# DLRM feature interaction and three-layer top network over 512 samples

A Trainium2 kernel in raw Bass, and a series of changes to it. Each change is traced through the code, then its result is given.

The kernel turns 26 embedding rows and a dense vector per sample into `feats`, forms pairwise dot products tile by tile in four tiles of 128, and runs a three-layer network on them. Small tables are looked up by one-hot matmuls over a split into `high_sb` and `low_sb`; the other rows are gathered by indirect DMA and transposed on the tensor engine. `schedule` builds one list of steps that the tensor, scalar and vector engines each walk in order, doing their own part of each step, while the sync queue loads tables into three rotating slots. Counting semaphores order the engines, and each increment is attached to the instruction that produces the data. The Trainium skill's page on PSUM states that the scalar and vector queues are strict FIFO and that matmuls complete in program order, so a count on a later instruction also covers earlier ones of the same engine.

## The inputs

The reference program's inputs, by name, type and shape:

~~~text
r_dense_features: float32 [512, 128]
ids: int32 [512, 26]
tbl_0: float32 [1000, 128]
tbl_1: float32 [12500, 128]
tbl_2: float32 [1250, 128]
tbl_3: float32 [1000, 128]
tbl_4: float32 [12500, 128]
tbl_5: float32 [1250, 128]
tbl_6: float32 [1000, 128]
tbl_7: float32 [125000, 128]
tbl_8: float32 [12500, 128]
tbl_9: float32 [1250, 128]
tbl_10: float32 [1250, 128]
tbl_11: float32 [1250, 128]
tbl_12: float32 [1250, 128]
tbl_13: float32 [12500, 128]
tbl_14: float32 [1250, 128]
tbl_15: float32 [1250, 128]
tbl_16: float32 [12500, 128]
tbl_17: float32 [12500, 128]
tbl_18: float32 [1000, 128]
tbl_19: float32 [1250, 128]
tbl_20: float32 [12500, 128]
tbl_21: float32 [1000, 128]
tbl_22: float32 [1250, 128]
tbl_23: float32 [12500, 128]
tbl_24: float32 [1000, 128]
tbl_25: float32 [1250, 128]
W_top1: float32 [607, 512]
b_top1: float32 [512]
W_top2: float32 [512, 256]
b_top2: float32 [256]
W_top3: float32 [256, 1]
~~~

## The kernel

This version passes the check below.

~~~python
import numpy as np
import concourse.bass as bass
from concourse import mybir
from contextlib import ExitStack
FP32 = mybir.dt.float32
FP32R = mybir.dt.float32r
BF16 = mybir.dt.bfloat16
INT32 = mybir.dt.int32
UINT32 = mybir.dt.uint32
ACT = mybir.ActivationFunctionType
ALU = mybir.AluOpType
P = 128
B = 512
D = 128
TABLE_ROWS = [1000, 12500, 1250, 1000, 12500, 1250, 1000, 125000, 12500, 1250, 1250, 1250, 1250,
              12500, 1250, 1250, 12500, 12500, 1000, 1250, 12500, 1000, 1250, 12500, 1000, 1250]
TABLES = len(TABLE_ROWS)
N = TABLES + 1
NPAD = 32
H1, H2 = 512, 256
F1, F2 = H1 // P, H2 // P
PAIRS = N * (N - 1) // 2
TILES = B // P
QUADS = P // NPAD
LOOKUP_FROM = [0, 0, 0, 0, 0, 0, 2, 2]
LOOKUPS = len(LOOKUP_FROM)
EARLY_LOOKUPS = LOOKUP_FROM.count(0)
BY_SIZE = sorted(range(TABLES), key=lambda f: TABLE_ROWS[f])
LOOKED_UP = BY_SIZE[:LOOKUPS]
GATHERED = sorted(BY_SIZE[LOOKUPS:])
SLOT_FEATURES = [f + 1 for f in LOOKED_UP] + [0] + [f + 1 for f in GATHERED]
DENSE_SLOT = LOOKUPS
FILL = 4
HALF = (N - 1) // 2
VECS = HALF + 1
VEC_SLOTS = -(-VECS // QUADS)
def gathered_slots(tile):
    return range(sum(first <= tile for first in LOOKUP_FROM), N)
def turn_fills(tile):
    slots = gathered_slots(tile)
    n = -(-len(slots) // FILL)
    return [range(max(slots.start, N - FILL * (n - k)), N - FILL * (n - k - 1)) for k in range(n)]
GATHERS = [(tile, slot) for tile in range(TILES) for slot in gathered_slots(tile) if slot != DENSE_SLOT]
GROUPS = P // QUADS
BANK = 512
GRAM_BANKS = 3
TURN_BANKS = 3
EARLY_TURNS = [2, 2, 2]
ROUND_GROUPS = [[16, 16], [16, 16], [16, 16], [16, 8, 8]]
FIRST_ROUND = [sum(len(rounds) for rounds in ROUND_GROUPS[:tile]) for tile in range(TILES + 1)]
def round_groups(tile, r):
    start = sum(ROUND_GROUPS[tile][:r])
    return range(start, start + ROUND_GROUPS[tile][r])
CHUNKS = [-(-TABLE_ROWS[f] // P) for f in LOOKED_UP]
CHUNKS_MAX = max(CHUNKS)
CHUNK_BASE = [sum(CHUNKS[:u]) for u in range(LOOKUPS + 1)]
TABLE_BUFS = 3
ONEHOT_MAX = max(n * (B - first * P) for n, first in zip(CHUNKS, LOOKUP_FROM))
WARM = [4, 4, 4, 4, 6, 2, 6]
WARM_UPS = 24
ACT_QUADS = 1
ACT_CHUNKS = 1
def dve_chunks(u):
    n = CHUNKS[u] - ACT_CHUNKS
    return [range(0, n // 2), range(n // 2, n)]
def chunk_rows(u, c):
    full = CHUNKS[u] - 1
    return P if c < full else TABLE_ROWS[LOOKED_UP[u]] - full * P
def chunk_row_ids():
    p = np.arange(P)
    columns = [p * (CHUNKS[u] - 1) + c if c < CHUNKS[u] - 1 else p + P * c
               for u in range(LOOKUPS) for c in range(CHUNKS[u])]
    return np.stack(columns, axis=1).astype(np.float32)
def pair_row(a, b):
    a, b = min(a, b), max(a, b)
    return D + a * N - a * (a + 1) // 2 + (b - a - 1)
def interaction_rows():
    rows = np.full((P, VEC_SLOTS), D + PAIRS + D)
    for t in range(VECS):
        for m in range(N):
            n = t if t < HALF and t < m <= t + HALF else t + HALF
            if m != n and m != t and (t < HALF or m < HALF):
                rows[(t % QUADS) * NPAD + m, t // QUADS] = pair_row(SLOT_FEATURES[n], SLOT_FEATURES[m])
    return rows
def schedule():
    steps = [("prepare", 0), ("prepare", 1)]
    def turns(tile, first, last):
        steps.extend(("turn", tile, k) for k in range(len(turn_fills(tile)))[first:last])
    for k in range(max(EARLY_LOOKUPS, len(turn_fills(0)))):
        if k < EARLY_LOOKUPS:
            steps.append(("lookup", k))
            if k + 2 < EARLY_LOOKUPS:
                steps.append(("prepare", k + 2))
        turns(0, k, k + 1)
    late = list(range(EARLY_LOOKUPS, LOOKUPS))
    steps += [("prepare", u) for u in late[:1]]
    def late_lookup():
        if late:
            u = late.pop(0)
            steps.append(("lookup", u))
            if late:
                steps.append(("prepare", u + 1))
    def grams(tile, first, last):
        steps.extend(("gram", tile, r) for r in range(len(ROUND_GROUPS[tile]))[first:last])
    def warm(count):
        steps.append(("warm", sum(kind == "gram" for kind, *_ in steps), count))
    warm(WARM[0])
    grams(0, 0, 1)
    turns(1, 0, 1)
    grams(0, 1, None)
    turns(1, 1, 2)
    warm(WARM[6])
    steps.append(("last_place", 0))
    late_lookup()
    turns(1, 2, None)
    for tile in range(1, TILES - 1):
        late_lookup()
        warm(WARM[1])
        grams(tile, 0, 1)
        turns(tile + 1, 0, 1)
        steps += [("layer1", tile - 1), ("relu1", tile - 1)]
        turns(tile + 1, 1, 2)
        grams(tile, 1, None)
        steps += [("last_place", tile), ("layer2", tile - 1)]
        turns(tile + 1, 2, 3)
        steps.append(("relu2", tile - 1))
        late_lookup()
        if tile == TILES - 2:
            warm(WARM[2])
            steps += [("layer1", tile), ("relu1", tile)]
        turns(tile + 1, 3, 4)
        steps += [("layer3", tile - 1), ("copy_y", tile - 1)]
        turns(tile + 1, 4, None)
    tile = TILES - 1
    warm(WARM[3])
    grams(tile, 0, 1)
    steps += [("layer2", tile - 1), ("relu2", tile - 1)]
    grams(tile, 1, 2)
    steps += [("layer3", tile - 1), ("copy_y", tile - 1)]
    grams(tile, 2, None)
    warm(WARM[4])
    steps += [("last_place", tile), ("layer1", tile), ("relu1", tile)]
    warm(WARM[5])
    steps += [("layer2", tile), ("relu2", tile), ("layer3", tile), ("copy_y", tile)]
    return steps
def dlrm_tower(nc, dense, ids, lookup_ids, row_ids, tables, w1_pairs, w1_dense, w2, w3, b1, b2,
               ident, low_mask, out):
    ctx = ExitStack()
    with ctx:
        def sb(name, shape, dt=FP32):
            return ctx.enter_context(nc.sbuf_tensor(name, shape, dt))
        def pb(name, shape):
            return ctx.enter_context(nc.psum_tensor(name, shape, FP32))
        def sem(name):
            return ctx.enter_context(nc.semaphore(name))
        ids_sb = sb("ids_sb", [P, TILES, TABLES], INT32)
        dense_sb = sb("dense_sb", [P, TILES, D])
        rows_sb = sb("rows_sb", [P, len(GATHERS), D])
        table_sb = sb("table_sb", [P, TABLE_BUFS, CHUNKS_MAX, D])
        lookup_ids_sb = sb("lookup_ids_sb", [P, TABLE_BUFS, B], INT32)
        high_sb = sb("high_sb", [P, 2, CHUNKS_MAX, D], FP32R)
        low_sb = sb("low_sb", [P, 2, CHUNKS_MAX, D], FP32R)
        row_ids_sb = sb("row_ids_sb", [P, CHUNK_BASE[LOOKUPS]])
        onehot_sb = sb("onehot_sb", [P, 2, ONEHOT_MAX], FP32R)
        zeros_sb = sb("zeros_sb", [P, BANK], BF16)
        ident_sb = sb("ident_sb", [P, P])
        mask_sb = sb("mask_sb", [P, HALF], INT32)
        w1p_sb = sb("w1p_sb", [P, VEC_SLOTS, H1])
        w1d_sb = sb("w1d_sb", [P, 2, H1])
        w2_sb = sb("w2_sb", [P, F1, H2])
        w3_sb = sb("w3_sb", [P, F2])
        b1_sb = sb("b1_sb", [P, F1])
        b2_sb = sb("b2_sb", [P, F2])
        feats = sb("feats", [P, B, NPAD])
        vecs = sb("vecs", [P, 2, VECS, GROUPS])
        pairs = sb("pairs", [P, VEC_SLOTS, 2, P])
        h1_sb = sb("h1_sb", [P, F1, P])
        h2_sb = sb("h2_sb", [P, F2, P])
        y_sb = table_sb[0:1, 0, 0:B // D, :].rearrange("p c d -> p (c d)")
        turn_ps = [pb(f"turn_ps{i}", [P, FILL, P]) for i in range(TURN_BANKS)]
        gram_ps = [pb(f"gram_ps{i}", [P, BANK]) for i in range(GRAM_BANKS)]
        h1_ps = pb("h1_ps", [P, F1, P])
        tail_ps = pb("tail_ps", [P, BANK])
        h2_ps = tail_ps[:, 0:H2].rearrange("p (f b) -> p f b", f=F2)
        y_ps = tail_ps[0:1, H2:H2 + P]
        ids_loaded = sem("ids_loaded")
        ident_loaded = sem("ident_loaded")
        dense_loaded = sem("dense_loaded")
        mask_loaded = sem("mask_loaded")
        row_ids_loaded = sem("row_ids_loaded")
        lookup_ids_loaded = [sem(f"lookup_ids_loaded{u}") for u in range(LOOKUPS)]
        table_loaded = [sem(f"table_loaded{u}") for u in range(LOOKUPS)]
        w1p_loaded = sem("w1p_loaded")
        w1d_loaded = sem("w1d_loaded")
        w2_loaded = sem("w2_loaded")
        small_loaded = sem("small_loaded")
        rows_gathered = [[sem(f"rows_gathered{t}_{k}") for k in range(len(turn_fills(t)))]
                         for t in range(TILES)]
        high_split = sem("high_split")
        low_split = sem("low_split")
        distance_made = sem("distance_made")
        onehot_dve = sem("onehot_dve")
        onehot_act = sem("onehot_act")
        chunk_used = sem("chunk_used")
        slots_zeroed = sem("slots_zeroed")
        zeros_made = sem("zeros_made")
        w1d_summed = sem("w1d_summed")
        turned = sem("turned")
        copied_act = sem("copied_act")
        copied_dve = sem("copied_dve")
        gram_done = sem("gram_done")
        high_taken = sem("high_taken")
        low_taken = sem("low_taken")
        placed_act = sem("placed_act")
        placed_dve = sem("placed_dve")
        h1_done = sem("h1_done")
        h1_relu = sem("h1_relu")
        h2_done = sem("h2_done")
        h2_relu = sem("h2_relu")
        y_done = sem("y_done")
        y_copied = sem("y_copied")
        y_stored = sem("y_stored")
        def onehots(u, chunks):
            rows = B - LOOKUP_FROM[u] * P
            at = onehot_sb[:, u % 2, chunks[0] * rows:(chunks[-1] + 1) * rows]
            return at.rearrange("p (c b) -> p c b", b=rows)
        steps = schedule()
        fills = [step for step in steps if step[0] in ("lookup", "turn")]
        def copier(step):
            if step[0] == "lookup" or step[1] == 0:
                return "act"
            return "act" if step[2] % 2 else "dve"
        copied = {"act": copied_act, "dve": copied_dve}
        def copies(i, engine):
            return sum(copier(step) == engine for step in fills[:i])
        def wait_copied(engine, i):
            for name, copied_by in copied.items():
                if copies(i, name):
                    engine.wait_ge(copied_by, copies(i, name))
        def run(own):
            for kind, *args in steps:
                if kind in own:
                    own[kind](*args)
        def wait_filled(engine, i):
            if fills[i][0] == "lookup":
                engine.wait_ge(chunk_used, CHUNK_BASE[fills[i][1] + 1])
            else:
                engine.wait_ge(turned, sum(kind == "turn" for kind, *_ in fills[:i + 1]))
        block = ctx.enter_context(nc.Block())
        @block.sync
        def _(sp):
            def load_lookup(u):
                at, table, full = u % TABLE_BUFS, tables[LOOKED_UP[u]], CHUNKS[u] - 1
                if u >= TABLE_BUFS:
                    sp.wait_ge(onehot_act, ACT_CHUNKS * (u - TABLE_BUFS + 1))
                    sp.wait_ge(onehot_dve, 2 * (u - TABLE_BUFS + 1))
                    sp.wait_ge(low_split, u - TABLE_BUFS + 1)
                sp.dma_start(lookup_ids_sb[:, at, :], lookup_ids[u:u + 1, :].to_broadcast([P, B])).then_inc(
                    lookup_ids_loaded[u], 16)
                sp.dma_start(table_sb[:, at, 0:full, :], table[0:full * P, :].rearrange(
                    "(p c) d -> p c d", c=full)).then_inc(table_loaded[u], 16)
                sp.dma_start(table_sb[0:chunk_rows(u, full), at, full, :],
                             table[full * P:, :]).then_inc(table_loaded[u], 16)
            sp.dma_start(ids_sb[:, :, :], ids).then_inc(ids_loaded, 16)
            sp.dma_start(row_ids_sb[:, :], row_ids).then_inc(row_ids_loaded, 16)
            load_lookup(0)
            sp.dma_start(ident_sb[:, :], ident).then_inc(ident_loaded, 16)
            sp.dma_start(dense_sb[:, :, :], dense).then_inc(dense_loaded, 16)
            for u in range(1, TABLE_BUFS):
                load_lookup(u)
            sp.dma_start(mask_sb[:, :], low_mask).then_inc(mask_loaded, 16)
            sp.dma_start(w1d_sb[:, :, :], w1_dense).then_inc(w1d_loaded, 16)
            sp.dma_start(b1_sb[:, :], b1).then_inc(small_loaded, 16)
            sp.dma_start(b2_sb[:, :], b2).then_inc(small_loaded, 16)
            sp.dma_start(w3_sb[:, :], w3).then_inc(small_loaded, 16)
            for u in range(TABLE_BUFS, LOOKUPS):
                load_lookup(u)
            sp.dma_start(w1p_sb[:, :, :], w1_pairs).then_inc(w1p_loaded, 16)
            sp.dma_start(w2_sb[:, :, :], w2).then_inc(w2_loaded, 16)
            sp.wait_ge(y_copied, TILES)
            sp.dma_start(out, y_sb[:, :]).then_inc(y_stored, 16)
            sp.wait_ge(y_stored, 16)
        @block.gpsimd
        def _(pool):
            pool.wait_ge(ids_loaded, 16)
            for tile in range(TILES):
                for k, slots in enumerate(turn_fills(tile)):
                    for slot in slots:
                        if slot != DENSE_SLOT:
                            f = SLOT_FEATURES[slot] - 1
                            pool.indirect_dma_start(
                                out=rows_sb[:, GATHERS.index((tile, slot)), :], out_offset=None, in_=tables[f],
                                in_offset=bass.IndirectOffsetOnAxis(
                                    ids_sb[:, tile, f:f + 1].bitcast(UINT32), 0),
                            ).then_inc(rows_gathered[tile][k], 16)
        @block.tensor
        def _(pe):
            def next_bank(step):
                i = fills.index(step)
                if i >= TURN_BANKS:
                    engine = copier(fills[i - TURN_BANKS])
                    pe.wait_ge(copied[engine], copies(i - TURN_BANKS + 1, engine))
                return turn_ps[i % TURN_BANKS]
            def turn(tile, k):
                bank, slots = next_bank(("turn", tile, k)), turn_fills(tile)[k]
                if tile == 0 and k == 0:
                    pe.wait_ge(ident_loaded, 16)
                    pe.wait_ge(dense_loaded, 16)
                if gathers := sum(slot != DENSE_SLOT for slot in slots):
                    pe.wait_ge(rows_gathered[tile][k], 16 * gathers)
                for n, slot in enumerate(slots):
                    rows = dense_sb[:, tile, :] if slot == DENSE_SLOT else rows_sb[:, GATHERS.index((tile, slot)), :]
                    last = nc.tensor.transpose(bank[:, n, :], rows, ident_sb[:, :])
                last.then_inc(turned, 1)
            def lookup(u):
                cols = slice(LOOKUP_FROM[u] * P, B)
                bank = next_bank(("lookup", u))[:, :, :].rearrange("p n b -> p (n b)")[:, cols]
                pe.wait_ge(high_split, u + 1)
                pe.wait_ge(low_split, u + 1)
                for c in range(CHUNKS[u]):
                    for part, chunks in enumerate(dve_chunks(u)):
                        if c == chunks[0]:
                            pe.wait_ge(onehot_dve, 2 * u + part + 1)
                    if c >= CHUNKS[u] - ACT_CHUNKS:
                        pe.wait_ge(onehot_act, ACT_CHUNKS * (u + 1) - (CHUNKS[u] - 1 - c))
                    rows = chunk_rows(u, c)
                    picked = onehots(u, [c])[0:rows, 0, :]
                    nc.tensor.matmul(bank, high_sb[0:rows, u % 2, c, :], picked, start=c == 0, stop=False)
                    nc.tensor.matmul(bank, low_sb[0:rows, u % 2, c, :], picked,
                                     start=False, stop=c == CHUNKS[u] - 1).then_inc(chunk_used, 1)
            def gram_round(tile, r):
                i = FIRST_ROUND[tile] + r
                if i == 0:
                    pe.wait_ge(slots_zeroed, 1)
                if r == 0:
                    wait_copied(pe, 1 + fills.index(("turn", tile, len(turn_fills(tile)) - 1)))
                if i >= GRAM_BANKS:
                    pe.wait_ge(low_taken, i - GRAM_BANKS + 1)
                for n, g in enumerate(round_groups(tile, r)):
                    for q in range(QUADS):
                        b = tile * P + q * GROUPS + g
                        last = nc.tensor.matmul(
                            gram_ps[i % GRAM_BANKS][q * NPAD:(q + 1) * NPAD, n * N:(n + 1) * N],
                            feats[:, b, :], feats[:, b, 0:N], start=True, stop=True)
                last.then_inc(gram_done, 1)
            def layer1(tile):
                cols = slice(tile * P, (tile + 1) * P)
                if tile == 0:
                    pe.wait_ge(w1p_loaded, 16)
                    pe.wait_ge(w1d_summed, 1)
                else:
                    pe.wait_ge(h1_relu, F1 * tile)
                pe.wait_ge(placed_dve, FIRST_ROUND[tile + 1])
                pe.wait_ge(placed_act, FIRST_ROUND[tile + 1])
                for f in range(F1):
                    fs = slice(f * P, (f + 1) * P)
                    nc.tensor.matmul(h1_ps[:, f, :], w1d_sb[:, 0, fs], feats[:, cols, DENSE_SLOT],
                                     start=True, stop=False)
                    for s in range(VEC_SLOTS):
                        k = min(QUADS, VECS - s * QUADS) * NPAD
                        last = nc.tensor.matmul(h1_ps[:, f, :], w1p_sb[0:k, s, fs], pairs[0:k, s, tile % 2, :],
                                                start=False, stop=s == VEC_SLOTS - 1)
                last.then_inc(h1_done, 1)
            def layer2(tile):
                if tile == 0:
                    pe.wait_ge(w2_loaded, 16)
                else:
                    pe.wait_ge(h2_relu, tile)
                    pe.wait_ge(y_copied, tile)
                for c in range(F2):
                    for f in range(F1):
                        if c == 0:
                            pe.wait_ge(h1_relu, F1 * tile + f + 1)
                        last = nc.tensor.matmul(h2_ps[:, c, :], w2_sb[:, f, c * P:(c + 1) * P], h1_sb[:, f, :],
                                                start=f == 0, stop=f == F1 - 1)
                last.then_inc(h2_done, 1)
            def layer3(tile):
                pe.wait_ge(h2_relu, tile + 1)
                if tile == 0:
                    pe.wait_ge(small_loaded, 48)
                for c in range(F2):
                    last = nc.tensor.matmul(y_ps, w3_sb[:, c:c + 1], h2_sb[:, c, :],
                                            start=c == 0, stop=c == F2 - 1)
                last.then_inc(y_done, 1)
            def warm(rounds, count):
                if rounds >= GRAM_BANKS and count:
                    pe.wait_ge(low_taken, rounds - GRAM_BANKS + 1)
                for _ in range(count):
                    nc.tensor.matmul(gram_ps[rounds % GRAM_BANKS][:, :], zeros_sb[:, 0:P], zeros_sb[:, :],
                                     start=True, stop=True)
            pe.wait_ge(zeros_made, 1)
            for _ in range(WARM_UPS):
                nc.tensor.matmul(gram_ps[0][:, :], zeros_sb[:, 0:P], zeros_sb[:, :], start=True, stop=True)
            run({"lookup": lookup, "turn": turn, "gram": gram_round, "warm": warm,
                 "layer1": layer1, "layer2": layer2, "layer3": layer3})
        def copy_fill(copy, i):
            kind, which, *k = fills[i]
            if kind == "lookup":
                cols = slice(LOOKUP_FROM[which] * P, B)
                return copy(feats[:, cols, which], turn_ps[i % TURN_BANKS][:, :, :].rearrange("p n b -> p (n b)")[:, cols])
            slots = turn_fills(which)[k[0]]
            return copy(feats[:, which * P:(which + 1) * P, slots.start:slots.stop].rearrange("p b n -> p n b"),
                        turn_ps[i % TURN_BANKS][:, 0:len(slots), :])
        def gram_columns(tile, r, first, count):
            n = ROUND_GROUPS[tile][r]
            at = gram_ps[(FIRST_ROUND[tile] + r) % GRAM_BANKS][:, 0:n * N].rearrange("p (g c) -> p g c", c=N)
            return at[:, :, first:first + count]
        def vec_places(tile, r, last):
            groups = round_groups(tile, r)
            return vecs[:, tile % 2, 0:last, groups.start:groups.stop].rearrange("p t g -> p g t")
        def place(engine, copy, placed, tile, r, quads):
            engine.wait_ge(low_taken, FIRST_ROUND[tile] + r + 1)
            if r == 0 and tile >= 2:
                engine.wait_ge(h1_done, tile - 1)
            groups = round_groups(tile, r)
            for to in quads:
                slots = len(range(to, VECS, QUADS))
                for q in range(QUADS):
                    b = q * GROUPS
                    last = copy(pairs[to * NPAD:(to + 1) * NPAD, 0:slots, tile % 2, b + groups.start:b + groups.stop],
                                vecs[q * NPAD:(q + 1) * NPAD, tile % 2, to:VECS:QUADS, groups.start:groups.stop])
            last.then_inc(placed, 1)
        @block.scalar
        def _(act):
            def copy_out(*step):
                if copier(step) == "act":
                    i = fills.index(step)
                    wait_filled(act, i)
                    copy_fill(nc.scalar.copy, i).then_inc(copied_act, 1)
            def prepare(u):
                at, full, rest = u % TABLE_BUFS, CHUNKS[u] - 1, chunk_rows(u, CHUNKS[u] - 1)
                cols = slice(LOOKUP_FROM[u] * P, B)
                act.wait_ge(table_loaded[u], 32)
                if u >= 2:
                    act.wait_ge(chunk_used, CHUNK_BASE[u - 1])
                nc.scalar.copy(high_sb[:, u % 2, 0:full, :], table_sb[:, at, 0:full, :])
                nc.scalar.copy(high_sb[0:rest, u % 2, full, :], table_sb[0:rest, at, full, :]).then_inc(high_split, 1)
                if u == 0:
                    act.wait_ge(row_ids_loaded, 16)
                act.wait_ge(lookup_ids_loaded[u], 16)
                chunks = range(CHUNKS[u] - ACT_CHUNKS, CHUNKS[u])
                for c in chunks:
                    row = CHUNK_BASE[u] + c
                    nc.scalar.activation(onehots(u, [c])[:, 0, :], lookup_ids_sb[:, at, cols], ACT.Abs,
                                         bias=row_ids_sb[:, row:row + 1], scale=-1.0).then_inc(distance_made, 1)
                for s, c in enumerate(chunks):
                    act.wait_ge(distance_made, u * ACT_CHUNKS + s + 1)
                    picked = onehots(u, [c])[:, 0, :]
                    nc.scalar.activation(picked, picked.bitcast(FP32), ACT.Relu,
                                         bias=1.0, scale=-1.0).then_inc(onehot_act, 1)
            def take_high(tile, r):
                i = FIRST_ROUND[tile] + r
                act.wait_ge(gram_done, i + 1)
                if r == 0 and tile >= 2:
                    act.wait_ge(placed_dve, FIRST_ROUND[tile - 1])
                nc.scalar.copy(vec_places(tile, r, VECS), gram_columns(tile, r, HALF, VECS)).then_inc(high_taken, 1)
                if r > 0:
                    place_part(tile, r - 1)
            def place_part(tile, r):
                place(act, nc.scalar.copy, placed_act, tile, r, range(QUADS - ACT_QUADS, QUADS))
            def copy_y(tile):
                act.wait_ge(y_done, tile + 1)
                if tile == 0:
                    act.wait_ge(low_split, LOOKUPS)
                nc.scalar.copy(y_sb[:, tile * P:(tile + 1) * P], y_ps).then_inc(y_copied, 1)
            run({"prepare": prepare, "lookup": lambda u: copy_out("lookup", u),
                 "turn": lambda tile, k: copy_out("turn", tile, k), "gram": take_high,
                 "last_place": lambda tile: place_part(tile, len(ROUND_GROUPS[tile]) - 1), "copy_y": copy_y})
        @block.vector
        def _(dve):
            def copy_out(*step):
                if copier(step) == "dve":
                    i = fills.index(step)
                    wait_filled(dve, i)
                    copy_fill(nc.vector.tensor_copy, i).then_inc(copied_dve, 1)
            def prepare(u):
                at, full, rest = u % TABLE_BUFS, CHUNKS[u] - 1, chunk_rows(u, CHUNKS[u] - 1)
                cols = slice(LOOKUP_FROM[u] * P, B)
                if u >= 2:
                    dve.wait_ge(chunk_used, CHUNK_BASE[u - 1])
                dve.wait_ge(lookup_ids_loaded[u], 16)
                for part, chunks in enumerate(dve_chunks(u)):
                    for c in chunks:
                        row = CHUNK_BASE[u] + c
                        last = nc.vector.tensor_scalar(onehots(u, [c])[:, 0, :], lookup_ids_sb[:, at, cols],
                                                       row_ids_sb[:, row:row + 1], None, ALU.is_equal)
                    last.then_inc(onehot_dve, 1)
                    if part == 0:
                        dve.wait_ge(high_split, u + 1)
                        nc.vector.tensor_tensor(low_sb[:, u % 2, 0:full, :], table_sb[:, at, 0:full, :],
                                                high_sb[:, u % 2, 0:full, :].bitcast(FP32), ALU.subtract)
                        nc.vector.tensor_tensor(low_sb[0:rest, u % 2, full, :], table_sb[0:rest, at, full, :],
                                                high_sb[0:rest, u % 2, full, :].bitcast(FP32),
                                                ALU.subtract).then_inc(low_split, 1)
            def take_low(tile, r):
                i = FIRST_ROUND[tile] + r
                if i == 0:
                    dve.wait_ge(w1d_loaded, 16)
                    nc.vector.tensor_tensor(w1d_sb[:, 0, :], w1d_sb[:, 0, :], w1d_sb[:, 1, :],
                                            ALU.add).then_inc(w1d_summed, 1)
                    dve.wait_ge(mask_loaded, 16)
                dve.wait_ge(high_taken, i + 1)
                where = mask_sb[:, :].unsqueeze(1).to_broadcast([P, ROUND_GROUPS[tile][r], HALF])
                nc.vector.copy_predicated(vec_places(tile, r, HALF), where,
                                          gram_columns(tile, r, 0, HALF)).then_inc(low_taken, 1)
                place(dve, nc.vector.tensor_copy, placed_dve, tile, r, range(QUADS - ACT_QUADS))
            def relu1(tile):
                dve.wait_ge(h1_done, tile + 1)
                if tile == 0:
                    dve.wait_ge(small_loaded, 48)
                else:
                    dve.wait_ge(h2_done, tile)
                for f in range(F1):
                    nc.vector.tensor_scalar(h1_sb[:, f, :], h1_ps[:, f, :], b1_sb[:, f:f + 1], 0.0,
                                            ALU.add, ALU.max).then_inc(h1_relu, 1)
            def relu2(tile):
                dve.wait_ge(h2_done, tile + 1)
                if tile > 0:
                    dve.wait_ge(y_done, tile)
                for c in range(F2):
                    last = nc.vector.tensor_scalar(h2_sb[:, c, :], h2_ps[:, c, :], b2_sb[:, c:c + 1], 0.0,
                                                   ALU.add, ALU.max)
                last.then_inc(h2_relu, 1)
            nc.vector.memset(zeros_sb[:, :], 0.0).then_inc(zeros_made, 1)
            nc.vector.memset(feats[:, :, N:NPAD], 0.0).then_inc(slots_zeroed, 1)
            dve.wait_ge(row_ids_loaded, 16)
            run({"prepare": prepare, "lookup": lambda u: copy_out("lookup", u),
                 "turn": lambda tile, k: copy_out("turn", tile, k), "gram": take_low,
                 "relu1": relu1, "relu2": relu2})
def kernel(**inputs):
    import concourse.bacc as bacc
    from concourse.bass_utils import run_bass_kernel_spmd
    host = {name: np.asarray(a) for name, a in inputs.items()}
    w1 = host["W_top1"]
    w1_padded = np.concatenate([w1, np.zeros((1, H1), w1.dtype)])
    m = np.arange(P)[:, None] % NPAD
    t = np.arange(HALF)[None, :]
    split = lambda a, parts: np.ascontiguousarray(a.reshape(parts, P, -1).transpose(1, 0, 2))
    arrays = {
        "dense": split(host["r_dense_features"], TILES),
        "ids": split(host["ids"], TILES),
        "lookup_ids": np.ascontiguousarray(host["ids"][:, LOOKED_UP].T),
        "row_ids": chunk_row_ids(),
        "w1_pairs": w1_padded[interaction_rows()],
        "w1_dense": np.ascontiguousarray(np.stack([w1[:D], w1[D + PAIRS:]], axis=1)),
        "w2": split(host["W_top2"], F1),
        "w3": np.ascontiguousarray(host["W_top3"].reshape(F2, P).T),
        "b1": np.ascontiguousarray(host["b_top1"].reshape(F1, P).T),
        "b2": np.ascontiguousarray(host["b_top2"].reshape(F2, P).T),
        "ident": np.eye(P, dtype=np.float32),
        "low_mask": ((m > t) & (m <= t + HALF)).astype(np.int32),
    }
    for f in range(TABLES):
        arrays[f"tbl_{f}"] = np.ascontiguousarray(host[f"tbl_{f}"])
    nc = bacc.Bacc("TRN2", target_bir_lowering=False, num_devices=1)
    aps = {name: nc.dram_tensor(f"in_{name}", a.shape, mybir.dt.from_np(a.dtype), kind="ExternalInput").ap()
           for name, a in arrays.items()}
    out = nc.dram_tensor("y", (1, B), FP32, kind="ExternalOutput").ap()
    tables = [aps.pop(f"tbl_{f}") for f in range(TABLES)]
    dlrm_tower(nc, tables=tables, out=out, **aps)
    result = run_bass_kernel_spmd(nc, [{f"in_{name}": a for name, a in arrays.items()}], core_ids=[0])
    return result.results[0]["y"].reshape(B, 1)
~~~

## The check

Each version is built for the chip and then run in the instruction-level simulator with its race detector on. The run must end, and the outputs must be finite and agree with the reference within bounds. A version can fail by a data race (a PSUM bank conflict among them), a semaphore race, a deadlock, NaN or inf, wrong values, a read of memory that it has not written, or a refusal by the build. The simulator fills memory that was never written with NaN and refuses most reads of bytes that still belong to an earlier tile.

## Change 1, to the kernel above

~~~diff
--- before.py
+++ after.py
@@ -22,7 +22,7 @@
 PAIRS = N * (N - 1) // 2
 TILES = B // P
 QUADS = P // NPAD
-LOOKUP_FROM = [0, 0, 0, 0, 0, 0, 2, 2]
+LOOKUP_FROM = [0, 0, 0, 0, 0, 0, 2, 2, 2]
 LOOKUPS = len(LOOKUP_FROM)
 EARLY_LOOKUPS = LOOKUP_FROM.count(0)
 BY_SIZE = sorted(range(TABLES), key=lambda f: TABLE_ROWS[f])
@@ -56,8 +56,8 @@
 CHUNK_BASE = [sum(CHUNKS[:u]) for u in range(LOOKUPS + 1)]
 TABLE_BUFS = 3
 ONEHOT_MAX = max(n * (B - first * P) for n, first in zip(CHUNKS, LOOKUP_FROM))
-WARM = [4, 4, 4, 4, 6, 2, 6]
-WARM_UPS = 24
+WARM = [3, 4, 4, 4, 6, 2, 0]
+WARM_UPS = 18
 ACT_QUADS = 1
 ACT_CHUNKS = 1
 def dve_chunks(u):
@@ -83,23 +83,21 @@
                 rows[(t % QUADS) * NPAD + m, t // QUADS] = pair_row(SLOT_FEATURES[n], SLOT_FEATURES[m])
     return rows
 def schedule():
-    steps = [("prepare", 0), ("prepare", 1)]
+    steps = []
+    def prepare(u):
+        if u < LOOKUPS and u not in prepared:
+            prepared.append(u)
+            steps.append(("prepare", u))
+    prepared = []
+    prepare(0)
+    prepare(1)
     def turns(tile, first, last):
         steps.extend(("turn", tile, k) for k in range(len(turn_fills(tile)))[first:last])
     for k in range(max(EARLY_LOOKUPS, len(turn_fills(0)))):
         if k < EARLY_LOOKUPS:
             steps.append(("lookup", k))
-            if k + 2 < EARLY_LOOKUPS:
-                steps.append(("prepare", k + 2))
+            prepare(k + 2)
         turns(0, k, k + 1)
-    late = list(range(EARLY_LOOKUPS, LOOKUPS))
-    steps += [("prepare", u) for u in late[:1]]
-    def late_lookup():
-        if late:
-            u = late.pop(0)
-            steps.append(("lookup", u))
-            if late:
-                steps.append(("prepare", u + 1))
     def grams(tile, first, last):
         steps.extend(("gram", tile, r) for r in range(len(ROUND_GROUPS[tile]))[first:last])
     def warm(count):
@@ -111,10 +109,12 @@
     turns(1, 1, 2)
     warm(WARM[6])
     steps.append(("last_place", 0))
-    late_lookup()
+    late = list(range(EARLY_LOOKUPS, LOOKUPS))
+    if late:
+        steps.append(("lookup", late.pop(0)))
     turns(1, 2, None)
+    prepare(EARLY_LOOKUPS + 1)
     for tile in range(1, TILES - 1):
-        late_lookup()
         warm(WARM[1])
         grams(tile, 0, 1)
         turns(tile + 1, 0, 1)
@@ -122,15 +122,19 @@
         turns(tile + 1, 1, 2)
         grams(tile, 1, None)
         steps += [("last_place", tile), ("layer2", tile - 1)]
+        if late:
+            steps.append(("lookup", late.pop(0)))
         turns(tile + 1, 2, 3)
         steps.append(("relu2", tile - 1))
-        late_lookup()
+        prepare(EARLY_LOOKUPS + 2)
         if tile == TILES - 2:
             warm(WARM[2])
             steps += [("layer1", tile), ("relu1", tile)]
         turns(tile + 1, 3, 4)
         steps += [("layer3", tile - 1), ("copy_y", tile - 1)]
         turns(tile + 1, 4, None)
+        if late:
+            steps.append(("lookup", late.pop(0)))
     tile = TILES - 1
     warm(WARM[3])
     grams(tile, 0, 1)
~~~

The change adds a ninth looked-up table that serves tiles 2 and 3, rewrites where `schedule` puts the late `prepare` and `lookup` steps, and trims the warm-up counts. Two things are to be checked: whether `prepare` refills `high_sb`, `low_sb` and `onehot_sb` only after the lookup two earlier has used them, and whether the `wait_copied` in `gram_round` covers every lookup whose columns of `feats` that tile reads.

`chunk_used` rises by one per chunk, on the `low_sb` matmul. `CHUNKS` is now six 8s and three 10s, so `CHUNK_BASE` begins 0, 8, 16 and passes 48, 58, 68. In `prepare(u)` the scalar and the vector engine both wait for `CHUNK_BASE[u - 1]`, the total through lookup `u - 2`. Prepares 6 and 7 directly follow lookups 4 and 5, and prepare 8 comes after lookup 7 and waits for 58, complete with lookup 6. Each `u % 2` half is refilled after its last use.

Tile 2 reads slots 0 to 8 from lookups. Lookup 8 is appended behind `turns(tile + 1, 4, None)`, so in `fills` it follows `("turn", 2, 4)`, yet in `steps` it precedes `("gram", 2, 0)`. The `wait_copied` in `gram_round` stops at that turn: 19 on `copied_act` and 6 on `copied_dve`. Lookup 8's copy is the 20th on `copied_act`.

PE therefore passes from lookup 8's matmuls into grams reading `feats[:, b, :]`, while the scalar engine, released by the same matmuls, writes slot 8 of those columns. No wait orders that write against the reads.

Verdict: it fails with a data race.

Result: the version failed with a data race.

~~~text
RaceCondition: Single-core race (core 0)
WRITE(feats) without proper synchronization with prior op READ(feats) which is PE instruction #532, but this WRITE is only synchronized with PE instructions through #527.
Prior Instruction I-977 :  PE Matmult wait:S[low_taken]>=2 out=[dt.float32@gram_ps1_set:[[512, 32], [1, 27]]] in=[dt.float32@feats_set+8192:[[16384, 128], [1, 27]], dt.float32@feats_set+8192:[[16384, 128], [1, 32]]] start_tensor_calc=True stop_tensor_calc=True tile_size=(128, 32) tile_position=(0, 0) 
Current Instruction I-1550 : ACT TensorCopy wait:S[chunk_used]>=78 out=[dt.float32@feats_set+8200:[[16384, 128], [32, 256]]] in=[dt.float32@turn_ps1_set+256:[[512, 128], [1, 256]]]  update:S[copied_act]++1
~~~

## Change 2, to the kernel above

~~~diff
--- before.py
+++ after.py
@@ -56,8 +56,8 @@
 CHUNK_BASE = [sum(CHUNKS[:u]) for u in range(LOOKUPS + 1)]
 TABLE_BUFS = 3
 ONEHOT_MAX = max(n * (B - first * P) for n, first in zip(CHUNKS, LOOKUP_FROM))
-WARM = [4, 4, 4, 4, 6, 2, 6]
-WARM_UPS = 24
+WARM = [3, 4, 4, 4, 6, 2, 0]
+WARM_UPS = 18
 ACT_QUADS = 1
 ACT_CHUNKS = 1
 def dve_chunks(u):
@@ -83,23 +83,24 @@
                 rows[(t % QUADS) * NPAD + m, t // QUADS] = pair_row(SLOT_FEATURES[n], SLOT_FEATURES[m])
     return rows
 def schedule():
-    steps = [("prepare", 0), ("prepare", 1)]
+    steps = []
+    def prepare(u):
+        if u < LOOKUPS and u not in prepared:
+            prepared.append(u)
+            steps.append(("prepare", u))
+    prepared = []
+    prepare(0)
+    prepare(1)
     def turns(tile, first, last):
         steps.extend(("turn", tile, k) for k in range(len(turn_fills(tile)))[first:last])
     for k in range(max(EARLY_LOOKUPS, len(turn_fills(0)))):
         if k < EARLY_LOOKUPS:
             steps.append(("lookup", k))
             if k + 2 < EARLY_LOOKUPS:
-                steps.append(("prepare", k + 2))
+                prepare(k + 2)
         turns(0, k, k + 1)
-    late = list(range(EARLY_LOOKUPS, LOOKUPS))
-    steps += [("prepare", u) for u in late[:1]]
-    def late_lookup():
-        if late:
-            u = late.pop(0)
-            steps.append(("lookup", u))
-            if late:
-                steps.append(("prepare", u + 1))
+        if k == EARLY_LOOKUPS - 2:
+            prepare(EARLY_LOOKUPS)
     def grams(tile, first, last):
         steps.extend(("gram", tile, r) for r in range(len(ROUND_GROUPS[tile]))[first:last])
     def warm(count):
@@ -111,10 +112,12 @@
     turns(1, 1, 2)
     warm(WARM[6])
     steps.append(("last_place", 0))
-    late_lookup()
+    late = list(range(EARLY_LOOKUPS, LOOKUPS))
+    if late:
+        steps.append(("lookup", late.pop(0)))
     turns(1, 2, None)
+    prepare(EARLY_LOOKUPS + 1)
     for tile in range(1, TILES - 1):
-        late_lookup()
         warm(WARM[1])
         grams(tile, 0, 1)
         turns(tile + 1, 0, 1)
@@ -122,15 +125,19 @@
         turns(tile + 1, 1, 2)
         grams(tile, 1, None)
         steps += [("last_place", tile), ("layer2", tile - 1)]
+        if late:
+            steps.append(("lookup", late.pop(0)))
         turns(tile + 1, 2, 3)
         steps.append(("relu2", tile - 1))
-        late_lookup()
+        prepare(EARLY_LOOKUPS + 2)
         if tile == TILES - 2:
             warm(WARM[2])
             steps += [("layer1", tile), ("relu1", tile)]
         turns(tile + 1, 3, 4)
         steps += [("layer3", tile - 1), ("copy_y", tile - 1)]
         turns(tile + 1, 4, None)
+        if late:
+            steps.append(("lookup", late.pop(0)))
     tile = TILES - 1
     warm(WARM[3])
     grams(tile, 0, 1)
@@ -333,7 +340,9 @@
                 if i == 0:
                     pe.wait_ge(slots_zeroed, 1)
                 if r == 0:
-                    wait_copied(pe, 1 + fills.index(("turn", tile, len(turn_fills(tile)) - 1)))
+                    needed = [("lookup", u) for u in range(LOOKUPS) if LOOKUP_FROM[u] <= tile]
+                    needed += [("turn", tile, k) for k in range(len(turn_fills(tile)))]
+                    wait_copied(pe, 1 + max(fills.index(step) for step in needed))
                 if i >= GRAM_BANKS:
                     pe.wait_ge(low_taken, i - GRAM_BANKS + 1)
                 for n, g in enumerate(round_groups(tile, r)):
~~~

The change moves the late `prepare` and `lookup` steps in `schedule`, trims the warm-up counts, and makes `gram_round` wait for the latest of the lookups and turns its tile needs. Two things are to be checked: whether `wait_copied` in `gram_round` covers each late lookup's copy into `feats`, and whether every wait on `chunk_used` in the moved `prepare` steps is met by lookups that come earlier in `steps`.

In `fills`, lookup 6 stands at index 14, behind `("turn", 1, 1)`, lookup 7 at index 21, behind `("turn", 2, 1)`, and `("turn", 2, 4)` at index 24. For tile 2 `needed` holds eight lookups and five turns, so the maximum is 24 and the wait asks for 25 copies: 19 on `copied_act` (eight lookups, six turns of tile 0, three of tile 1, two of tile 2) and 6 on `copied_dve`. Both late copies are among the 19. They write columns 256 to 511, which the grams of tiles 0 and 1 do not read.

`CHUNK_BASE` is 0, 8, 16, 24, 32, 40, 48, 58, 68. `prepare(6)` follows `("turn", 0, 4)` and waits for 40, given by lookups 0 to 4. `prepare(7)` follows `turns(1, 2, None)` and waits for 48, given by lookups 0 to 5. `prepare(EARLY_LOOKUPS + 2)` is 8 and fails `u < LOOKUPS`. Lookups 6 and 7 each follow their own prepare, and `copy_y(0)`, which needs `low_split` at 8, follows `prepare(7)`. Each of these waits is met by steps earlier in the list.

Verdict: it passes the check.

Result: the version passed the check.

## Change 3, to the kernel above

~~~diff
--- before.py
+++ after.py
@@ -56,8 +56,8 @@
 CHUNK_BASE = [sum(CHUNKS[:u]) for u in range(LOOKUPS + 1)]
 TABLE_BUFS = 3
 ONEHOT_MAX = max(n * (B - first * P) for n, first in zip(CHUNKS, LOOKUP_FROM))
-WARM = [4, 4, 4, 4, 6, 2, 6]
-WARM_UPS = 24
+WARM = [3, 4, 4, 4, 6, 2, 0]
+WARM_UPS = 18
 ACT_QUADS = 1
 ACT_CHUNKS = 1
 def dve_chunks(u):
@@ -84,64 +84,40 @@
     return rows
 def schedule():
     steps = [("prepare", 0), ("prepare", 1)]
-    def turns(tile, first, last):
-        steps.extend(("turn", tile, k) for k in range(len(turn_fills(tile)))[first:last])
-    for k in range(max(EARLY_LOOKUPS, len(turn_fills(0)))):
-        if k < EARLY_LOOKUPS:
-            steps.append(("lookup", k))
-            if k + 2 < EARLY_LOOKUPS:
-                steps.append(("prepare", k + 2))
-        turns(0, k, k + 1)
-    late = list(range(EARLY_LOOKUPS, LOOKUPS))
-    steps += [("prepare", u) for u in late[:1]]
-    def late_lookup():
-        if late:
-            u = late.pop(0)
+    def lookup(u):
+        if u < LOOKUPS:
             steps.append(("lookup", u))
-            if late:
-                steps.append(("prepare", u + 1))
-    def grams(tile, first, last):
-        steps.extend(("gram", tile, r) for r in range(len(ROUND_GROUPS[tile]))[first:last])
-    def warm(count):
-        steps.append(("warm", sum(kind == "gram" for kind, *_ in steps), count))
-    warm(WARM[0])
-    grams(0, 0, 1)
-    turns(1, 0, 1)
-    grams(0, 1, None)
-    turns(1, 1, 2)
-    warm(WARM[6])
-    steps.append(("last_place", 0))
-    late_lookup()
-    turns(1, 2, None)
-    for tile in range(1, TILES - 1):
-        late_lookup()
-        warm(WARM[1])
-        grams(tile, 0, 1)
-        turns(tile + 1, 0, 1)
-        steps += [("layer1", tile - 1), ("relu1", tile - 1)]
-        turns(tile + 1, 1, 2)
-        grams(tile, 1, None)
-        steps += [("last_place", tile), ("layer2", tile - 1)]
-        turns(tile + 1, 2, 3)
-        steps.append(("relu2", tile - 1))
-        late_lookup()
-        if tile == TILES - 2:
-            warm(WARM[2])
-            steps += [("layer1", tile), ("relu1", tile)]
-        turns(tile + 1, 3, 4)
-        steps += [("layer3", tile - 1), ("copy_y", tile - 1)]
-        turns(tile + 1, 4, None)
-    tile = TILES - 1
-    warm(WARM[3])
-    grams(tile, 0, 1)
-    steps += [("layer2", tile - 1), ("relu2", tile - 1)]
-    grams(tile, 1, 2)
-    steps += [("layer3", tile - 1), ("copy_y", tile - 1)]
-    grams(tile, 2, None)
-    warm(WARM[4])
-    steps += [("last_place", tile), ("layer1", tile), ("relu1", tile)]
-    warm(WARM[5])
-    steps += [("layer2", tile), ("relu2", tile), ("layer3", tile), ("copy_y", tile)]
+            if u + 2 < LOOKUPS:
+                steps.append(("prepare", u + 2))
+    first = LOOKUP_FROM.count(0)
+    for k in range(max(first, len(turn_fills(0)))):
+        if k < first:
+            lookup(k)
+        if k < len(turn_fills(0)):
+            steps.append(("turn", 0, k))
+    for tile in range(TILES):
+        turns = [("turn", tile + 1, k) for k in range(len(turn_fills(tile + 1)))] if tile + 1 < TILES else []
+        late = turns[-2:] if tile == TILES - 2 else []
+        turns = turns[:len(turns) - len(late)]
+        rounds = len(ROUND_GROUPS[tile])
+        for r in range(rounds):
+            steps.append(("gram", tile, r))
+            if tile == 0:
+                lookup(first + r)
+            if tile == 1 and r == 0:
+                steps += [("layer1", 0), ("relu1", 0)]
+            share = -(-len(turns) // (rounds - r))
+            steps += turns[:share]
+            turns = turns[share:]
+        if tile > 0:
+            steps.append(("layer2", tile - 1))
+        steps.append(("last_place", tile))
+        if tile > 0:
+            steps.append(("relu2", tile - 1))
+        if tile > 0:
+            steps += [("layer1", tile), ("relu1", tile), ("layer3", tile - 1), ("copy_y", tile - 1)]
+        steps += late
+    steps += [(kind, TILES - 1) for kind in ("layer2", "relu2", "layer3", "copy_y")]
     return steps
 def dlrm_tower(nc, dense, ids, lookup_ids, row_ids, tables, w1_pairs, w1_dense, w2, w3, b1, b2,
                ident, low_mask, out):
@@ -333,7 +309,9 @@
                 if i == 0:
                     pe.wait_ge(slots_zeroed, 1)
                 if r == 0:
-                    wait_copied(pe, 1 + fills.index(("turn", tile, len(turn_fills(tile)) - 1)))
+                    needed = [("lookup", u) for u in range(LOOKUPS) if LOOKUP_FROM[u] <= tile]
+                    needed += [("turn", tile, k) for k in range(len(turn_fills(tile)))]
+                    wait_copied(pe, 1 + max(fills.index(step) for step in needed))
                 if i >= GRAM_BANKS:
                     pe.wait_ge(low_taken, i - GRAM_BANKS + 1)
                 for n, g in enumerate(round_groups(tile, r)):
~~~

The change replaces `schedule` with a shorter loop without warm steps, and has `gram_round` wait for the latest of the lookups and turns its tile needs. Two things are to be checked: whether the new order lets every engine's waits be met by steps that come earlier, and whether `h1_ps`, `tail_ps` and `pairs` are each rewritten only after the previous tile's readers are done.

The loop emits `("prepare", u + 2)` directly behind `("lookup", u)`, and that prepare waits for the `chunk_used` total through lookup `u`. Lookups 6 and 7 each follow one of the two gram rounds of tile 0. `layer1(tile)` waits for 2, 4, 6 and 9 on `placed_dve` and `placed_act`; `last_place` of the same tile, which gives the final `placed_act`, precedes it. `("layer2", tile - 1)` precedes `("relu1", tile)`, which awaits `h2_done`, and `("copy_y", tile - 1)` precedes `("layer2", tile)`, which awaits `y_copied`. Within a gram step the chain runs PE, scalar, vector. The waits point backwards in a list that all three engines walk.

`layer1(tile)` rewrites `h1_ps` once `h1_relu` reaches `F1 * tile`, four increments per `relu1`. `layer2(tile)` rewrites `tail_ps` once `h2_relu` and `y_copied` both reach `tile`, which covers its two readers. `pairs` alternates on `tile % 2`, and `place` at `r == 0` waits for `h1_done` at `tile - 1`, the end of `layer1(tile - 2)`. Each buffer is rewritten after the readers of its previous contents.

Verdict: it passes the check.

Result: the version passed the check.

## Change 4, on top of change 3

~~~diff
--- before.py
+++ after.py
@@ -56,10 +56,10 @@
 CHUNK_BASE = [sum(CHUNKS[:u]) for u in range(LOOKUPS + 1)]
 TABLE_BUFS = 3
 ONEHOT_MAX = max(n * (B - first * P) for n, first in zip(CHUNKS, LOOKUP_FROM))
-WARM = [3, 4, 4, 4, 6, 2, 0]
-WARM_UPS = 18
+LOOKUP_PS = 2
+WARM_UPS = 24
 ACT_QUADS = 1
-ACT_CHUNKS = 1
+ACT_CHUNKS = 2
 def dve_chunks(u):
     n = CHUNKS[u] - ACT_CHUNKS
     return [range(0, n // 2), range(n // 2, n)]
@@ -309,9 +309,7 @@
                 if i == 0:
                     pe.wait_ge(slots_zeroed, 1)
                 if r == 0:
-                    needed = [("lookup", u) for u in range(LOOKUPS) if LOOKUP_FROM[u] <= tile]
-                    needed += [("turn", tile, k) for k in range(len(turn_fills(tile)))]
-                    wait_copied(pe, 1 + max(fills.index(step) for step in needed))
+                    wait_copied(pe, 1 + fills.index(("turn", tile, len(turn_fills(tile)) - 1)))
                 if i >= GRAM_BANKS:
                     pe.wait_ge(low_taken, i - GRAM_BANKS + 1)
                 for n, g in enumerate(round_groups(tile, r)):
~~~

The change gives the scalar engine two one-hot chunks per lookup instead of one, raises `WARM_UPS`, and lets `gram_round` wait only up to its tile's last turn. Two things are to be checked: whether every lookup that a tile reads from `feats` precedes that tile's last turn in `fills`, and whether the counts awaited on `distance_made` and `onehot_act` match two chunks per lookup.

`schedule` appends `("lookup", 5)` before `("turn", 0, 5)`, the last turn of tile 0, and lookups 6 and 7 each after one of the gram rounds of tile 0, ahead of every turn of tile 2. Tiles 0 and 1 read lookups 0 to 5; tiles 2 and 3 read all eight. In each tile the last turn therefore has a larger index in `fills` than every lookup that tile reads, and `wait_copied` up to that turn counts those copies.

With `ACT_CHUNKS = 2`, `prepare(u)` on the scalar engine increments `distance_made` twice and awaits `u * ACT_CHUNKS + s + 1`, that is `2u + 1` and `2u + 2`. `onehot_act` also rises twice. In `lookup`, `ACT_CHUNKS * (u + 1) - (CHUNKS[u] - 1 - c)` gives `2u + 1` for the next-to-last chunk and `2u + 2` for the last. `load_lookup(u)` awaits `2(u - 2)`, which is both chunks of `prepare(u - 3)`. The vector engine keeps 6 or 8 chunks, in ranges of 3 and 3 or 4 and 4, with two `onehot_dve` increments. All chunks are made once and awaited by matching counts.

Verdict: it passes the check.

Result: the version passed the check.

## Change 5, to the kernel above

~~~diff
--- before.py
+++ after.py
@@ -196,6 +196,7 @@
         small_loaded = sem("small_loaded")
         rows_gathered = [[sem(f"rows_gathered{t}_{k}") for k in range(len(turn_fills(t)))]
                          for t in range(TILES)]
+        ids_in_psum = sem("ids_in_psum")
         high_split = sem("high_split")
         low_split = sem("low_split")
         distance_made = sem("distance_made")
@@ -253,7 +254,6 @@
                 at, table, full = u % TABLE_BUFS, tables[LOOKED_UP[u]], CHUNKS[u] - 1
                 if u >= TABLE_BUFS:
                     sp.wait_ge(onehot_act, ACT_CHUNKS * (u - TABLE_BUFS + 1))
-                    sp.wait_ge(onehot_dve, 2 * (u - TABLE_BUFS + 1))
                     sp.wait_ge(low_split, u - TABLE_BUFS + 1)
                 sp.dma_start(lookup_ids_sb[:, at, :], lookup_ids[u:u + 1, :].to_broadcast([P, B])).then_inc(
                     lookup_ids_loaded[u], 16)
~~~

The change removes the wait on `onehot_dve` from `load_lookup` and declares a semaphore, `ids_in_psum`, that nothing uses. Two things are to be checked: whether `onehot_act` and `low_split` together show that the vector engine has finished reading a slot of `lookup_ids_sb` before it is reloaded, and whether they show that all readers of the same slot of `table_sb` are done.

With `TABLE_BUFS = 3`, `load_lookup(3)` refills slot 0 of `lookup_ids_sb`, which lookup 0 used. Table 0 has 8 chunks and `ACT_CHUNKS = 1`, so `dve_chunks(0)` is chunks 0 to 2 and chunks 3 to 6. In the vector engine's `prepare(0)`, part 0 compares three chunks, then the two subtractions run and the second gives `low_split`; only after that does part 1 compare chunks 3 to 6, reading `lookup_ids_sb[:, at, cols]` four more times.

`load_lookup(3)` now waits for `onehot_act` at 1 and `low_split` at 1. The first comes from the scalar engine's own chunk 7 and says nothing of the vector engine. The second fires before part 1 starts. The sync queue can then start the DMA into slot 0 while part 1 is reading it: a write unordered against four reads.

For `table_sb` the readers are the high copies and the two subtractions. The subtractions wait for `high_split`, and `low_split` is on the later of them, so in a FIFO queue it covers all of these readers. The unused semaphore changes nothing. The ids slot alone is unprotected.

Verdict: it fails with a data race.

Result: the version failed with a data race.

~~~text
RaceCondition: Single-core race (core 0)
WRITE(lookup_ids_sb) without proper synchronization with prior op READ(lookup_ids_sb) which is DVE instruction #11, but this WRITE is only synchronized with DVE instructions through #7. The current op is SDMA packets on HWDGE queue of SP (qSPDynamicHW) engines 0,1,2,3,4,5,6,7,8,9,10,11,12,13,14,15 (#18 on engine 0).
Prior Instruction I-1589 : DVE TensorScalarPtr out=[dt.float32r@onehot_sb_set+3072:[[8192, 128], [1, 512]]] in=[dt.int32@lookup_ids_sb_set:[[1536, 128], [1, 512]], dt.float32@row_ids_sb_set+6:[[68, 128], [1, 1]]] op0=AluOpType.is_equal reverse0=False op1=AluOpType.bypass reverse1=False apply_transpose=False is_tensor_scalar_addr=False is_scalar_tensor_tensor=False is_tensor_tensor_scan=False negate_second_output=False  update:S[onehot_dve]++1
[cut]
~~~

## Change 6, on top of change 2

~~~diff
--- before.py
+++ after.py
@@ -260,7 +260,6 @@
                 at, table, full = u % TABLE_BUFS, tables[LOOKED_UP[u]], CHUNKS[u] - 1
                 if u >= TABLE_BUFS:
                     sp.wait_ge(onehot_act, ACT_CHUNKS * (u - TABLE_BUFS + 1))
-                    sp.wait_ge(onehot_dve, 2 * (u - TABLE_BUFS + 1))
                     sp.wait_ge(low_split, u - TABLE_BUFS + 1)
                 sp.dma_start(lookup_ids_sb[:, at, :], lookup_ids[u:u + 1, :].to_broadcast([P, B])).then_inc(
                     lookup_ids_loaded[u], 16)
~~~

The change removes from `load_lookup` the wait on `onehot_dve` that came before a slot of `lookup_ids_sb` and `table_sb` is reloaded. Two things are to be checked: whether `low_split` shows that the high and low splits have both finished reading the slot of `table_sb`, and whether the two remaining waits show that both parts of the vector engine's `prepare` have finished reading `lookup_ids_sb`.

A slot of `table_sb` is read by two scalar copies into `high_sb` and two vector subtractions into `low_sb`. The second copy gives `high_split`; the vector engine awaits `high_split` at `u + 1` before subtracting, and the second subtraction gives `low_split`. `low_split` at `u - TABLE_BUFS + 1` therefore shows that both splits of the slot's previous table are finished.

`lookup_ids_sb` has the scalar engine's `ACT.Abs` read of the last chunk, covered by `onehot_act`, and the vector comparisons. For lookup 0, `dve_chunks(0)` gives chunks 0 to 2 as part 0 and 3 to 6 as part 1. The code places the subtractions under `if part == 0:`, so the order on the vector engine is three comparisons, two subtractions with `low_split`, then four comparisons.

`load_lookup(3)` reuses slot 0 and now waits for `onehot_act` at 1 and `low_split` at 1. Both counts are reachable with part 1 still to run. The DMA writing `lookup_ids_sb[:, at, :]` is then unordered against the four reads of part 1, whose completion the removed wait for `onehot_dve` at 2 ensured.

Verdict: it fails with a data race.

Result: the version failed with a data race.

~~~text
RaceCondition: Single-core race (core 0)
WRITE(lookup_ids_sb) without proper synchronization with prior op READ(lookup_ids_sb) which is DVE instruction #11, but this WRITE is only synchronized with DVE instructions through #7. The current op is SDMA packets on HWDGE queue of SP (qSPDynamicHW) engines 0,1,2,3,4,5,6,7,8,9,10,11,12,13,14,15 (#18 on engine 0).
Prior Instruction I-1576 : DVE TensorScalarPtr out=[dt.float32r@onehot_sb_set+3072:[[8192, 128], [1, 512]]] in=[dt.int32@lookup_ids_sb_set:[[1536, 128], [1, 512]], dt.float32@row_ids_sb_set+6:[[68, 128], [1, 1]]] op0=AluOpType.is_equal reverse0=False op1=AluOpType.bypass reverse1=False apply_transpose=False is_tensor_scalar_addr=False is_scalar_tensor_tensor=False is_tensor_tensor_scan=False negate_second_output=False  update:S[onehot_dve]++1
[cut]
~~~

## Change 7, on top of change 4

~~~diff
--- before.py
+++ after.py
@@ -22,9 +22,8 @@
 PAIRS = N * (N - 1) // 2
 TILES = B // P
 QUADS = P // NPAD
-LOOKUP_FROM = [0, 0, 0, 0, 0, 0, 2, 2]
+LOOKUP_FROM = [0, 0, 0, 0, 0, 0, 2]
 LOOKUPS = len(LOOKUP_FROM)
-EARLY_LOOKUPS = LOOKUP_FROM.count(0)
 BY_SIZE = sorted(range(TABLES), key=lambda f: TABLE_ROWS[f])
 LOOKED_UP = BY_SIZE[:LOOKUPS]
 GATHERED = sorted(BY_SIZE[LOOKUPS:])
@@ -45,7 +44,6 @@
 BANK = 512
 GRAM_BANKS = 3
 TURN_BANKS = 3
-EARLY_TURNS = [2, 2, 2]
 ROUND_GROUPS = [[16, 16], [16, 16], [16, 16], [16, 8, 8]]
 FIRST_ROUND = [sum(len(rounds) for rounds in ROUND_GROUPS[:tile]) for tile in range(TILES + 1)]
 def round_groups(tile, r):
@@ -159,6 +157,7 @@
         tail_ps = pb("tail_ps", [P, BANK])
         h2_ps = tail_ps[:, 0:H2].rearrange("p (f b) -> p f b", f=F2)
         y_ps = tail_ps[0:1, H2:H2 + P]
+        ids_ps = [h1_ps[:, :, :].rearrange("p f b -> p (f b)"), tail_ps]
         ids_loaded = sem("ids_loaded")
         ident_loaded = sem("ident_loaded")
         dense_loaded = sem("dense_loaded")
@@ -172,6 +171,7 @@
         small_loaded = sem("small_loaded")
         rows_gathered = [[sem(f"rows_gathered{t}_{k}") for k in range(len(turn_fills(t)))]
                          for t in range(TILES)]
+        ids_in_psum = sem("ids_in_psum")
         high_split = sem("high_split")
         low_split = sem("low_split")
         distance_made = sem("distance_made")
@@ -229,7 +229,6 @@
                 at, table, full = u % TABLE_BUFS, tables[LOOKED_UP[u]], CHUNKS[u] - 1
                 if u >= TABLE_BUFS:
                     sp.wait_ge(onehot_act, ACT_CHUNKS * (u - TABLE_BUFS + 1))
-                    sp.wait_ge(onehot_dve, 2 * (u - TABLE_BUFS + 1))
                     sp.wait_ge(low_split, u - TABLE_BUFS + 1)
                 sp.dma_start(lookup_ids_sb[:, at, :], lookup_ids[u:u + 1, :].to_broadcast([P, B])).then_inc(
                     lookup_ids_loaded[u], 16)
@@ -309,7 +308,9 @@
                 if i == 0:
                     pe.wait_ge(slots_zeroed, 1)
                 if r == 0:
-                    wait_copied(pe, 1 + fills.index(("turn", tile, len(turn_fills(tile)) - 1)))
+                    needed = [("lookup", u) for u in range(LOOKUPS) if LOOKUP_FROM[u] <= tile]
+                    needed += [("turn", tile, k) for k in range(len(turn_fills(tile)))]
+                    wait_copied(pe, 1 + max(fills.index(step) for step in needed))
                 if i >= GRAM_BANKS:
                     pe.wait_ge(low_taken, i - GRAM_BANKS + 1)
                 for n, g in enumerate(round_groups(tile, r)):
@@ -367,7 +368,7 @@
             pe.wait_ge(zeros_made, 1)
             for _ in range(WARM_UPS):
                 nc.tensor.matmul(gram_ps[0][:, :], zeros_sb[:, 0:P], zeros_sb[:, :], start=True, stop=True)
-            run({"lookup": lookup, "turn": turn, "gram": gram_round, "warm": warm,
+            run({"lookup": lookup, "turn": turn, "gram": gram_round,
                  "layer1": layer1, "layer2": layer2, "layer3": layer3})
         def copy_fill(copy, i):
             kind, which, *k = fills[i]
@@ -406,6 +407,10 @@
             def prepare(u):
                 at, full, rest = u % TABLE_BUFS, CHUNKS[u] - 1, chunk_rows(u, CHUNKS[u] - 1)
                 cols = slice(LOOKUP_FROM[u] * P, B)
+                act.wait_ge(lookup_ids_loaded[u], 16)
+                if u >= LOOKUP_PS:
+                    act.wait_ge(onehot_dve, 2 * (u - LOOKUP_PS + 1))
+                nc.scalar.copy(ids_ps[u % LOOKUP_PS][:, cols], lookup_ids_sb[:, at, cols]).then_inc(ids_in_psum, 1)
                 act.wait_ge(table_loaded[u], 32)
                 if u >= 2:
                     act.wait_ge(chunk_used, CHUNK_BASE[u - 1])
@@ -413,7 +418,6 @@
                 nc.scalar.copy(high_sb[0:rest, u % 2, full, :], table_sb[0:rest, at, full, :]).then_inc(high_split, 1)
                 if u == 0:
                     act.wait_ge(row_ids_loaded, 16)
-                act.wait_ge(lookup_ids_loaded[u], 16)
                 chunks = range(CHUNKS[u] - ACT_CHUNKS, CHUNKS[u])
                 for c in chunks:
                     row = CHUNK_BASE[u] + c
~~~

The change drops one lookup, adds a scalar-engine copy of ids into `ids_ps`, removes the `onehot_dve` wait in `load_lookup`, and has `gram_round` wait for the latest of the lookups and turns its tile needs. Two things are to be checked: whether `load_lookup` refills `lookup_ids_sb` only after all its readers finish, and whether the copies into `ids_ps` finish before `layer1` and `layer2` write those banks.

The change adds a copy of ids into `ids_ps`, yet the vector engine's `prepare` still compares `lookup_ids_sb[:, at, cols]`. For lookup 0, with 8 chunks and `ACT_CHUNKS = 2`, `dve_chunks(0)` is chunks 0 to 2 and 3 to 5. The vector engine compares three chunks, runs the subtractions that give `low_split`, and then compares chunks 3 to 5 from slot 0.

`load_lookup(3)` refills slot 0 after `onehot_act` at 2 and `low_split` at 1. The scalar engine gives the first from its own chunks 6 and 7; its new `onehot_dve` wait applies only from `u >= LOOKUP_PS`, so `prepare(0)` skips it. The second fires before the last three comparisons. The DMA can write slot 0 while they read it, and nothing orders the two.

The `ids_ps` banks are safe. Each copy precedes the `high_split` increment of its lookup in the scalar queue, and PE awaits `high_split` at 6 in `lookup(5)` and 7 in `lookup(6)`, both before `layer1(0)` and `layer2(0)`. The fault is the refill of `lookup_ids_sb` under its vector readers.

Verdict: it fails with a data race.

Result: the version failed with a data race.

~~~text
RaceCondition: Single-core race (core 0)
WRITE(lookup_ids_sb) without proper synchronization with prior op READ(lookup_ids_sb) which is DVE instruction #10, but this WRITE is only synchronized with DVE instructions through #7. The current op is SDMA packets on HWDGE queue of SP (qSPDynamicHW) engines 0,1,2,3,4,5,6,7,8,9,10,11,12,13,14,15 (#18 on engine 0).
Prior Instruction I-1556 : DVE TensorScalarPtr out=[dt.float32r@onehot_sb_set+2560:[[8192, 128], [1, 512]]] in=[dt.int32@lookup_ids_sb_set:[[1536, 128], [1, 512]], dt.float32@row_ids_sb_set+5:[[58, 128], [1, 1]]] op0=AluOpType.is_equal reverse0=False op1=AluOpType.bypass reverse1=False apply_transpose=False is_tensor_scalar_addr=False is_scalar_tensor_tensor=False is_tensor_tensor_scan=False negate_second_output=False  update:S[onehot_dve]++1
[cut]
~~~
